# Table look-ups for small blocks 1, 3 and 5 as three-part bf16 matmuls, with the parts staged in the product ring

A Trainium2 kernel in raw Bass, reviewed for correctness before it was run.

## The reference

~~~python
import numpy as np
import jax
import jax.numpy as jnp
def _softmax(x, axis=-1):
    return jax.nn.softmax(x, axis=axis)
def _gelu(x):
    return jax.nn.gelu(x, approximate=True)
def _silu(x):
    return jax.nn.silu(x)
def _sigmoid(x):
    return jax.nn.sigmoid(x)
def _layernorm(x, axis=-1, eps=1e-05):
    m = jnp.mean(x, axis=axis, keepdims=True)
    v = jnp.var(x, axis=axis, keepdims=True)
    return (x - m) / jnp.sqrt(v + eps)
def _scatter_add(tgt, idx, src, axis=0):
    return tgt.at[idx].add(src)
def _segment_sum(src, seg, n):
    return jax.ops.segment_sum(src, seg, n)
kernel_name = 'mk_dlrm_tower_d1_rec_r8_503080'
def setup_inputs(seed: int=0):
    np.random.seed(seed)
    _w = jnp.asarray
    def _rec_inputs():
        import jax
        import jax.numpy as jnp
        _tk = jax.random.key(seed)
        dense_ctx = jax.random.normal(jax.random.fold_in(_tk, 190), (512, 16), jnp.float32)
        ids = jnp.stack([jax.random.randint(jax.random.fold_in(_tk, 200 + f), (512,), 0, v, jnp.int32) for f, v in enumerate([1000, 12500, 12500, 1000, 12500, 12500, 125000, 12500, 12500, 12500, 1000, 12500, 1250, 1000, 1250, 1250, 12500, 12500, 125000, 1000, 12500, 1250, 1000, 1000, 1250, 12500, 12500, 12500, 1000, 1000, 1250, 1000, 1250, 1000, 1000, 1000, 12500, 1250, 12500, 1000])], axis=1)
        tbl_0 = 0.05 * jax.random.normal(jax.random.fold_in(_tk, 500 + 0), (1000, 64), jnp.float32)
        tbl_1 = 0.05 * jax.random.normal(jax.random.fold_in(_tk, 500 + 1), (12500, 64), jnp.float32)
        tbl_2 = 0.05 * jax.random.normal(jax.random.fold_in(_tk, 500 + 2), (12500, 64), jnp.float32)
        tbl_3 = 0.05 * jax.random.normal(jax.random.fold_in(_tk, 500 + 3), (1000, 64), jnp.float32)
        tbl_4 = 0.05 * jax.random.normal(jax.random.fold_in(_tk, 500 + 4), (12500, 64), jnp.float32)
        tbl_5 = 0.05 * jax.random.normal(jax.random.fold_in(_tk, 500 + 5), (12500, 64), jnp.float32)
        tbl_6 = 0.05 * jax.random.normal(jax.random.fold_in(_tk, 500 + 6), (125000, 64), jnp.float32)
        tbl_7 = 0.05 * jax.random.normal(jax.random.fold_in(_tk, 500 + 7), (12500, 64), jnp.float32)
        tbl_8 = 0.05 * jax.random.normal(jax.random.fold_in(_tk, 500 + 8), (12500, 64), jnp.float32)
        tbl_9 = 0.05 * jax.random.normal(jax.random.fold_in(_tk, 500 + 9), (12500, 64), jnp.float32)
        tbl_10 = 0.05 * jax.random.normal(jax.random.fold_in(_tk, 500 + 10), (1000, 64), jnp.float32)
        tbl_11 = 0.05 * jax.random.normal(jax.random.fold_in(_tk, 500 + 11), (12500, 64), jnp.float32)
        tbl_12 = 0.05 * jax.random.normal(jax.random.fold_in(_tk, 500 + 12), (1250, 64), jnp.float32)
        tbl_13 = 0.05 * jax.random.normal(jax.random.fold_in(_tk, 500 + 13), (1000, 64), jnp.float32)
        tbl_14 = 0.05 * jax.random.normal(jax.random.fold_in(_tk, 500 + 14), (1250, 64), jnp.float32)
        tbl_15 = 0.05 * jax.random.normal(jax.random.fold_in(_tk, 500 + 15), (1250, 64), jnp.float32)
        tbl_16 = 0.05 * jax.random.normal(jax.random.fold_in(_tk, 500 + 16), (12500, 64), jnp.float32)
        tbl_17 = 0.05 * jax.random.normal(jax.random.fold_in(_tk, 500 + 17), (12500, 64), jnp.float32)
        tbl_18 = 0.05 * jax.random.normal(jax.random.fold_in(_tk, 500 + 18), (125000, 64), jnp.float32)
        tbl_19 = 0.05 * jax.random.normal(jax.random.fold_in(_tk, 500 + 19), (1000, 64), jnp.float32)
        tbl_20 = 0.05 * jax.random.normal(jax.random.fold_in(_tk, 500 + 20), (12500, 64), jnp.float32)
        tbl_21 = 0.05 * jax.random.normal(jax.random.fold_in(_tk, 500 + 21), (1250, 64), jnp.float32)
        tbl_22 = 0.05 * jax.random.normal(jax.random.fold_in(_tk, 500 + 22), (1000, 64), jnp.float32)
        tbl_23 = 0.05 * jax.random.normal(jax.random.fold_in(_tk, 500 + 23), (1000, 64), jnp.float32)
        tbl_24 = 0.05 * jax.random.normal(jax.random.fold_in(_tk, 500 + 24), (1250, 64), jnp.float32)
        tbl_25 = 0.05 * jax.random.normal(jax.random.fold_in(_tk, 500 + 25), (12500, 64), jnp.float32)
        tbl_26 = 0.05 * jax.random.normal(jax.random.fold_in(_tk, 500 + 26), (12500, 64), jnp.float32)
        tbl_27 = 0.05 * jax.random.normal(jax.random.fold_in(_tk, 500 + 27), (12500, 64), jnp.float32)
        tbl_28 = 0.05 * jax.random.normal(jax.random.fold_in(_tk, 500 + 28), (1000, 64), jnp.float32)
        tbl_29 = 0.05 * jax.random.normal(jax.random.fold_in(_tk, 500 + 29), (1000, 64), jnp.float32)
        tbl_30 = 0.05 * jax.random.normal(jax.random.fold_in(_tk, 500 + 30), (1250, 64), jnp.float32)
        tbl_31 = 0.05 * jax.random.normal(jax.random.fold_in(_tk, 500 + 31), (1000, 64), jnp.float32)
        tbl_32 = 0.05 * jax.random.normal(jax.random.fold_in(_tk, 500 + 32), (1250, 64), jnp.float32)
        tbl_33 = 0.05 * jax.random.normal(jax.random.fold_in(_tk, 500 + 33), (1000, 64), jnp.float32)
        tbl_34 = 0.05 * jax.random.normal(jax.random.fold_in(_tk, 500 + 34), (1000, 64), jnp.float32)
        tbl_35 = 0.05 * jax.random.normal(jax.random.fold_in(_tk, 500 + 35), (1000, 64), jnp.float32)
        tbl_36 = 0.05 * jax.random.normal(jax.random.fold_in(_tk, 500 + 36), (12500, 64), jnp.float32)
        tbl_37 = 0.05 * jax.random.normal(jax.random.fold_in(_tk, 500 + 37), (1250, 64), jnp.float32)
        tbl_38 = 0.05 * jax.random.normal(jax.random.fold_in(_tk, 500 + 38), (12500, 64), jnp.float32)
        tbl_39 = 0.05 * jax.random.normal(jax.random.fold_in(_tk, 500 + 39), (1000, 64), jnp.float32)
        _rk = jax.random.fold_in(_tk, 7)
        W_top1 = 0.0354441 * jax.random.normal(jax.random.fold_in(_tk, 801), (796, 512), jnp.float32)
        W_top2 = 0.0441942 * jax.random.normal(jax.random.fold_in(_tk, 802), (512, 256), jnp.float32)
        W_top3 = 0.0625 * jax.random.normal(jax.random.fold_in(_tk, 803), (256, 1), jnp.float32)
        b_top1 = jnp.zeros((512,), jnp.float32)
        b_top2 = jnp.zeros((256,), jnp.float32)
        return (dense_ctx, ids, tbl_0, tbl_1, tbl_2, tbl_3, tbl_4, tbl_5, tbl_6, tbl_7, tbl_8, tbl_9, tbl_10, tbl_11, tbl_12, tbl_13, tbl_14, tbl_15, tbl_16, tbl_17, tbl_18, tbl_19, tbl_20, tbl_21, tbl_22, tbl_23, tbl_24, tbl_25, tbl_26, tbl_27, tbl_28, tbl_29, tbl_30, tbl_31, tbl_32, tbl_33, tbl_34, tbl_35, tbl_36, tbl_37, tbl_38, tbl_39, W_top1, b_top1, W_top2, b_top2, W_top3)
    dense_ctx, ids, tbl_0, tbl_1, tbl_2, tbl_3, tbl_4, tbl_5, tbl_6, tbl_7, tbl_8, tbl_9, tbl_10, tbl_11, tbl_12, tbl_13, tbl_14, tbl_15, tbl_16, tbl_17, tbl_18, tbl_19, tbl_20, tbl_21, tbl_22, tbl_23, tbl_24, tbl_25, tbl_26, tbl_27, tbl_28, tbl_29, tbl_30, tbl_31, tbl_32, tbl_33, tbl_34, tbl_35, tbl_36, tbl_37, tbl_38, tbl_39, W_top1, b_top1, W_top2, b_top2, W_top3 = _rec_inputs()
    def _L0_rec_setup():
        import jax, jax.numpy as jnp
        import numpy as np
        def _pair_indices(num_fields):
            i_idx, j_idx = np.triu_indices(num_fields, k=1)
            return (jnp.asarray(i_idx), jnp.asarray(j_idx))
        key = jax.random.key(seed)
        k1, k2 = jax.random.split(key)
        B, F, D = (256, 40, 64)
        P = F * (F - 1) // 2
        x = jax.random.normal(k1, (B, F, D), dtype=jnp.float32)
        W = jax.random.normal(k2, (P, D, D), dtype=jnp.float32) * (1.0 / np.sqrt(D))
        return {'x': x, 'W': W}
    _L0_rec_all = _L0_rec_setup()
    _L0_rec_in = {k: v for k, v in _L0_rec_all.items() if k in ('W',)}
    del _L0_rec_all
    return {'dense_ctx': dense_ctx, 'ids': ids, 'tbl_0': tbl_0, 'tbl_1': tbl_1, 'tbl_2': tbl_2, 'tbl_3': tbl_3, 'tbl_4': tbl_4, 'tbl_5': tbl_5, 'tbl_6': tbl_6, 'tbl_7': tbl_7, 'tbl_8': tbl_8, 'tbl_9': tbl_9, 'tbl_10': tbl_10, 'tbl_11': tbl_11, 'tbl_12': tbl_12, 'tbl_13': tbl_13, 'tbl_14': tbl_14, 'tbl_15': tbl_15, 'tbl_16': tbl_16, 'tbl_17': tbl_17, 'tbl_18': tbl_18, 'tbl_19': tbl_19, 'tbl_20': tbl_20, 'tbl_21': tbl_21, 'tbl_22': tbl_22, 'tbl_23': tbl_23, 'tbl_24': tbl_24, 'tbl_25': tbl_25, 'tbl_26': tbl_26, 'tbl_27': tbl_27, 'tbl_28': tbl_28, 'tbl_29': tbl_29, 'tbl_30': tbl_30, 'tbl_31': tbl_31, 'tbl_32': tbl_32, 'tbl_33': tbl_33, 'tbl_34': tbl_34, 'tbl_35': tbl_35, 'tbl_36': tbl_36, 'tbl_37': tbl_37, 'tbl_38': tbl_38, 'tbl_39': tbl_39, 'W_top1': W_top1, 'b_top1': b_top1, 'W_top2': W_top2, 'b_top2': b_top2, 'W_top3': W_top3, 'L0_rec_W': _L0_rec_in['W']}
def reference(dense_ctx, ids, tbl_0, tbl_1, tbl_2, tbl_3, tbl_4, tbl_5, tbl_6, tbl_7, tbl_8, tbl_9, tbl_10, tbl_11, tbl_12, tbl_13, tbl_14, tbl_15, tbl_16, tbl_17, tbl_18, tbl_19, tbl_20, tbl_21, tbl_22, tbl_23, tbl_24, tbl_25, tbl_26, tbl_27, tbl_28, tbl_29, tbl_30, tbl_31, tbl_32, tbl_33, tbl_34, tbl_35, tbl_36, tbl_37, tbl_38, tbl_39, W_top1, b_top1, W_top2, b_top2, W_top3, L0_rec_W):
    import jax
    import jax.numpy as jnp
    def _L0_rec_ref(x, W):
        import jax, jax.numpy as jnp
        import numpy as np
        def _pair_indices(num_fields):
            i_idx, j_idx = np.triu_indices(num_fields, k=1)
            return (jnp.asarray(i_idx), jnp.asarray(j_idx))
        B, F, D = x.shape
        i_idx, j_idx = _pair_indices(F)
        vi = x[:, i_idx, :]
        vj = x[:, j_idx, :]
        viW = jnp.einsum('bpd,pde->bpe', vi, W)
        out = jnp.einsum('bpe,bpe->bp', viW, vj)
        return out
    e = jnp.stack([tbl_0[ids[:, 0]], tbl_1[ids[:, 1]], tbl_2[ids[:, 2]], tbl_3[ids[:, 3]], tbl_4[ids[:, 4]], tbl_5[ids[:, 5]], tbl_6[ids[:, 6]], tbl_7[ids[:, 7]], tbl_8[ids[:, 8]], tbl_9[ids[:, 9]], tbl_10[ids[:, 10]], tbl_11[ids[:, 11]], tbl_12[ids[:, 12]], tbl_13[ids[:, 13]], tbl_14[ids[:, 14]], tbl_15[ids[:, 15]], tbl_16[ids[:, 16]], tbl_17[ids[:, 17]], tbl_18[ids[:, 18]], tbl_19[ids[:, 19]], tbl_20[ids[:, 20]], tbl_21[ids[:, 21]], tbl_22[ids[:, 22]], tbl_23[ids[:, 23]], tbl_24[ids[:, 24]], tbl_25[ids[:, 25]], tbl_26[ids[:, 26]], tbl_27[ids[:, 27]], tbl_28[ids[:, 28]], tbl_29[ids[:, 29]], tbl_30[ids[:, 30]], tbl_31[ids[:, 31]], tbl_32[ids[:, 32]], tbl_33[ids[:, 33]], tbl_34[ids[:, 34]], tbl_35[ids[:, 35]], tbl_36[ids[:, 36]], tbl_37[ids[:, 37]], tbl_38[ids[:, 38]], tbl_39[ids[:, 39]]], axis=1)
    z = _L0_rec_ref(e, L0_rec_W)
    z = z.reshape(z.shape[0], -1)
    h = jnp.concatenate([z, dense_ctx], axis=1)
    h = jnp.maximum(h @ W_top1 + b_top1, 0.0)
    h = jnp.maximum(h @ W_top2 + b_top2, 0.0)
    y = h @ W_top3
    return y
_drawn_inputs = setup_inputs
def setup_inputs(seed=0):
    import zlib
    import numpy as np
    out = dict(_drawn_inputs(seed))
    spreads = {'b_top1': (0.0, 0.1), 'b_top2': (0.0, 0.1)}
    factors = {}
    for name, (base, spread) in spreads.items():
        noise = np.random.default_rng([zlib.crc32(name.encode()), seed]).standard_normal(out[name].shape)
        drawn = base * np.exp(spread * noise) if base else spread * noise
        out[name] = jnp.asarray(drawn.astype(out[name].dtype))
    for name, factor in factors.items():
        out[name] = (out[name] * factor).astype(out[name].dtype)
    return out
~~~

## The kernel before

This version passed the check below.

~~~python
from contextlib import ExitStack
import numpy as np
import concourse.bass as bass
from concourse import mybir
F32 = mybir.dt.float32
I32 = mybir.dt.int32
ALU = mybir.AluOpType
ACT = mybir.ActivationFunctionType
P = 128
B = 512
BT = B // P
F = 40
D = 64
NB = F // 2
DENSE = 16
H1, H2 = 512, 256
M1, M2 = H1 // P, H2 // P
NQ = NB // 2
SMALL = 1000
TC = -(-SMALL // P)
SMALL_BLOCKS = [0, 1, 3, 5]
NSM = len(SMALL_BLOCKS)
GATHERED = [k for k in range(NB) if k not in SMALL_BLOCKS]
LO, HI = 0, 1
def slots_in_order():
    slots = []
    for k in range(NB):
        slots += [("unit", k, q, h) for q in range(k // 2) for h in (LO, HI)]
        if k % 2:
            slots += [("cell", k, k // 2, 0), ("diag", k, k // 2, 0)]
    return slots
SLOTS = slots_in_order()
NS = len(SLOTS)
AT = {s: n for n, s in enumerate(SLOTS)}
FIRST_SLOT = [0] + [next(n for n, s in enumerate(SLOTS) if s[1] == k) for k in range(1, NB)]
QUAD_END = [AT["diag", 2 * m + 1, m, 0] for m in range(NQ)]
W_AT = {n: at for at, n in enumerate(n for n, s in enumerate(SLOTS) if s[0] != "diag")}
PIECE = 8
NP = -(-len(W_AT) // PIECE)
PIECE_LAST = [max(n for n, at in W_AT.items() if at // PIECE == q) for q in range(NP)]
RW = 5
FOLDED = {6: 3, 7: 4, 8: 6, 9: 9}
FOLDS_AFTER = [0] * 22 + [2, 2, 2, 2, 2, 3, 1, 3, 7, 0]
def batches_in_order():
    out = []
    for m in range(NQ):
        units = [(k, q) for k in (2 * m, 2 * m + 1) for q in range(m)]
        n = FOLDED.get(m, 0)
        for j in range(m):
            out.append(("units", m, units[2 * j:2 * j + 2], (j + 1) * n // m > j * n // m))
        out.append(("quad", m, [], False))
    return out
BATCHES = batches_in_order()
NBATCH = len(BATCHES)
FOLDS = [u for what, m, us, folded in BATCHES if folded for u in us]
PR, UR = 20, 3
GR, XR = 4, 4
OHR = 7
def outputs(b):
    what, m, units, folded = BATCHES[b]
    out = []
    for k, q in units:
        for a in range(2):
            halves = [(AT["unit", k, q, h], a) for h in ((LO,) if folded else (LO, HI))]
            out.append((halves, [(2 * k + a, 4 * q + f) for f in range(4)]))
    if what == "quad":
        for a in range(2):
            out.append(([(AT["cell", 2 * m + 1, m, 0], a)], [(4 * m + a, 4 * m + 2 + f) for f in range(2)]))
        out.append(([(AT["diag", 2 * m + 1, m, 0], 0)], [(4 * m + 2, 4 * m + 3), (4 * m, 4 * m + 1)]))
    return out
def places():
    out, bank, used = [], 0, [0] * 4
    for b in range(NBATCH):
        widths = [len(pairs) for _, pairs in outputs(b)]
        if any(u + w > 32 for u, w in zip(used, widths)):
            bank, used = bank + 1, [0] * 4
        out.append((bank, used[:len(widths)]))
        for g, w in enumerate(widths):
            used[g] += w
    return out
PLACES = places()
NZ = PLACES[-1][0] + 1
BANK_END = [max(b for b in range(NBATCH) if PLACES[b][0] == t) for t in range(NZ)]
OPENS = {(t, g): min(b for b in range(NBATCH) if PLACES[b][0] == t and len(PLACES[b][1]) > g)
         for t in range(NZ) for g in range(4)}
CLOSES = {(t, g): max(b for b in range(NBATCH) if PLACES[b][0] == t and len(PLACES[b][1]) > g)
          for t in range(NZ) for g in range(4)}
def batch_last(b):
    what, m, units, _ = BATCHES[b]
    return AT[("unit",) + tuple(units[-1]) + (HI,)] if units else QUAD_END[m]
SLOT_BATCH = {}
for _b in range(NBATCH):
    what, m, units, _ = BATCHES[_b]
    for _u in units:
        SLOT_BATCH[AT[("unit",) + _u + (LO,)]] = SLOT_BATCH[AT[("unit",) + _u + (HI,)]] = _b
    if what == "quad":
        SLOT_BATCH[QUAD_END[m] - 1] = SLOT_BATCH[QUAD_END[m]] = _b
def groups():
    out = []
    for b in range(NBATCH):
        if b and len(out[-1]) == 1 and PLACES[b][0] == PLACES[b - 1][0]:
            out[-1].append(b)
        else:
            out.append([b])
    return out
GROUPS = groups()
LAG = 3
FOLD_LAG = 10
def sum_slots():
    at = [max(batch_last(b) + (FOLD_LAG if BATCHES[b][3] else LAG) for b in g) for g in GROUPS]
    return [min(max(at[:n + 1]), NS) for n in range(len(GROUPS))]
SUM_SLOT = sum_slots()
def sum_slot(group):
    return SUM_SLOT[GROUPS.index(group)]
BANK_END_SLOT = [next(sum_slot(g) for g in GROUPS if b in g) for b in BANK_END]
DENSE_ROW = (NZ - 1) * P + P - DENSE
PRODS = [0]
for _s in SLOTS:
    PRODS.append(PRODS[-1] + (2 if _s[0] == "diag" else 1))
def item_slot(k):
    if k < 2:
        return 0
    return max(FIRST_SLOT[k] - (1 if k < 4 else 2), FIRST_SLOT[k - 1])
def look_up_slot(k):
    return 0 if k < 4 else item_slot(k) - 2
W1_AT = 12
WARM = 5
def program(nc, ids, ids_small, small, row_of, w_cell, w_diag, tables, w1, w2, w3, b1, b2, dense, ident, sel, sel4, out):
    with ExitStack() as ctx:
        def sb(name, shape, dt=F32):
            return ctx.enter_context(nc.sbuf_tensor(name, shape, dt))
        def psum(name, shape):
            return ctx.enter_context(nc.psum_tensor(name, shape, F32))
        def sem(name):
            return ctx.enter_context(nc.semaphore(name))
        ids_sb = sb("ids_sb", [P, BT, F], I32)
        gath = sb("gath", [P, GR, BT, 2, D])
        xt = sb("xt", [P, XR, B])
        xq = sb("xq", [P, NQ, 2, B])
        row_sb = sb("row_sb", [P, TC])
        w_ring = sb("w_ring", [P, RW, PIECE * P])
        wd_sb = sb("wd_sb", [P, NB // 2, D])
        prod = sb("prod", [P, PR, 2, B])
        ident_sb = sb("ident_sb", [P, P])
        sel_sb = sb("sel_sb", [P, 62])
        sel4_sb = sb("sel4_sb", [P, 60])
        w3_sb = sb("w3_sb", [P, M2])
        b1_sb = sb("b1_sb", [P, M1])
        b2_sb = sb("b2_sb", [P, M2])
        late = sb("late", [P, 2 * NZ * B + M1 * H2])
        one_hot = xq[:, NQ - OHR:NQ, :, :]
        z_sb = late[:, 0:NZ * B].rearrange("p (t n) -> p t n", n=B)
        w1_sb = late[:, NZ * B:2 * NZ * B].rearrange("p (t n) -> p t n", n=H1)
        w2_sb = late[:, 2 * NZ * B:].rearrange("p (t n) -> p t n", n=H2)
        small_sb = late[:, 0:2 * NSM * TC * D].rearrange("p (f c d) -> p f c d", c=TC, d=D)
        ids_bc = late[:, 2 * NSM * TC * D:2 * NSM * (TC * D + B)].bitcast(I32).rearrange("p (f n) -> p f n", n=B)
        h1_sb = prod[:, 0:2, :, :].rearrange("p a c n -> p (a c) n")
        h2_sb = prod[:, 2, :, :]
        y_sb = prod[0:1, 3, 0, :]
        zeros = prod[:, PR - 1, :, :]
        u = psum("u", [P, UR, 2, B])
        xp = psum("xp", [P, B])
        zp = psum("zp", [P, B])
        h1_ps = [u[:, (NS - 3 + m // 2) % UR, m % 2, :] for m in range(M1)]
        h2_ps, y_ps = u[:, (NS - 1) % UR, :, :], xp[0:1, :]
        warm_ready = sem("warm_ready")
        ids_in = sem("ids_in")
        row_in = sem("row_in")
        small_in = [sem(f"small_in{s}") for s in range(NSM)]
        small_first_in = sem("small_first_in")
        ids_bc_in = [sem(f"ids_bc_in{s}") for s in range(NSM)]
        ident_in = sem("ident_in")
        sel_in = sem("sel_in")
        diag_in = sem("diag_in")
        w_in = [sem(f"w_in{r}") for r in range(RW)]
        tower_in = sem("tower_in")
        gathered = [sem(f"gathered{r}") for r in range(GR)]
        hot_ready = sem("hot_ready")
        hot_used = sem("hot_used")
        item_done = sem("item_done")
        x_ready = sem("x_ready")
        xq_ready = sem("xq_ready")
        u_filled = sem("u_filled")
        prod_ready = sem("prod_ready")
        folded = sem("folded")
        summed = sem("summed")
        z_ready = sem("z_ready")
        h1_mm = sem("h1_mm")
        h1_act = sem("h1_act")
        h1_dve = sem("h1_dve")
        h2_mm = sem("h2_mm")
        h2_act = sem("h2_act")
        h2_dve = sem("h2_dve")
        y_mm = sem("y_mm")
        y_ready = sem("y_ready")
        stored = sem("stored")
        block = ctx.enter_context(nc.Block())
        @block.sync
        def _(sp):
            def load_small(s):
                sp.dma_start(ids_bc[:, 2 * s:2 * s + 2, :],
                             ids_small[:, 2 * s:2 * s + 2, :]).then_inc(ids_bc_in[s], 16)
                sp.dma_start(small_sb[:, 2 * s:2 * s + 2, :, :],
                             small[:, 2 * s:2 * s + 2, :, :]).then_inc(small_in[s], 16)
            def load_w(q):
                if q >= RW:
                    sp.wait_ge(u_filled, PIECE_LAST[q - RW] + 1)
                sp.dma_start(w_ring[:, q % RW, :], w_cell[q]).then_inc(w_in[q % RW], 16)
            sp.dma_start(ids_sb[:, :, :], ids).then_inc(ids_in, 16)
            sp.dma_start(ids_bc[:, 0:2, :], ids_small[:, 0:2, :]).then_inc(ids_bc_in[0], 16)
            sp.dma_start(small_sb[:, 0:2, 0:TC // 2, :], small[:, 0:2, 0:TC // 2, :]).then_inc(small_first_in, 16)
            sp.dma_start(small_sb[:, 0:2, TC // 2:TC, :], small[:, 0:2, TC // 2:TC, :]).then_inc(small_in[0], 16)
            sp.dma_start(ident_sb[:, :], ident).then_inc(ident_in, 16)
            load_small(1)
            load_w(0)
            sp.dma_start(sel_sb[:, :], sel).then_inc(sel_in, 16)
            sp.dma_start(sel4_sb[:, :], sel4).then_inc(sel_in, 16)
            sp.dma_start(wd_sb[:, :, :], w_diag).then_inc(diag_in, 16)
            sp.wait_ge(gathered[0], 16 * 2 * BT)
            load_small(2)
            for q in range(1, NP):
                g, half = 1 + (q - 1) // 2, (q - 1) % 2
                if g < len(GATHERED):
                    sp.wait_ge(gathered[g % GR], 16 * BT * (2 * (g // GR) + 1 + half))
                load_w(q)
                if q == 2:
                    load_small(3)
                if q == W1_AT:
                    sp.wait_ge(item_done, SMALL_BLOCKS[-1] + 1)
                    sp.dma_start(w1_sb, w1).then_inc(tower_in, 16)
                    sp.dma_start(w2_sb, w2).then_inc(tower_in, 16)
                    sp.dma_start(w3_sb[:, :], w3).then_inc(tower_in, 16)
                    sp.dma_start(b1_sb[:, :], b1).then_inc(tower_in, 16)
                    sp.dma_start(b2_sb[:, :], b2).then_inc(tower_in, 16)
                    sp.dma_start(z_sb[P - DENSE:P, NZ - 1, :], dense).then_inc(tower_in, 16)
            sp.wait_ge(y_ready, 1)
            sp.dma_start(out, y_sb).then_inc(stored, 16)
            sp.wait_ge(stored, 16)
        @block.gpsimd
        def _(pool):
            def gather(g, half):
                k = GATHERED[g]
                f = 2 * k + half
                if half == 0 and g:
                    pool.wait_ge(gathered[(g - 1) % GR], 16 * 2 * BT * ((g - 1) // GR + 1))
                if half == 0 and g >= GR:
                    pool.wait_ge(item_done, GATHERED[g - GR] + 1)
                if half and g:
                    pool.wait_ge(gathered[g % GR], 16 * BT * (2 * (g // GR) + 1))
                for t in range(BT):
                    pool.indirect_dma_start(
                        gath[:, g % GR, t, half, :], None, tables[f],
                        bass.IndirectOffsetOnAxis(ap=ids_sb[:, t, f:f + 1], axis=0),
                    ).then_inc(gathered[g % GR], 16)
            def fold(k, q):
                lo, hi = AT["unit", k, q, LO], AT["unit", k, q, HI]
                pool.wait_ge(prod_ready, PRODS[hi + 1])
                pool.tensor_tensor(prod[:, lo % PR, :, :], prod[:, lo % PR, :, :], prod[:, hi % PR, :, :],
                                   ALU.add).then_inc(folded, 1)
            pool.wait_ge(ids_in, 16)
            done = 0
            for g in range(len(GATHERED)):
                for half in range(2):
                    gather(g, half)
                    for k, q in FOLDS[done:done + FOLDS_AFTER[2 * g + half]]:
                        fold(k, q)
                    done += FOLDS_AFTER[2 * g + half]
            for k, q in FOLDS[done:]:
                fold(k, q)
        @block.scalar
        def _(act):
            act.dma_start(row_sb[:, :], row_of).then_inc(row_in, 16)
            def take_sums(t):
                act.wait_ge(summed, BANK_END[t] + 1)
                act.activation(z_sb[:, t, :], zp[:, :], ACT.Copy).then_inc(z_ready, 1)
            for k in range(NB):
                for t in range(NZ - 1):
                    if k and item_slot(k - 1) <= BANK_END_SLOT[t] < item_slot(k):
                        take_sums(t)
                act.wait_ge(item_done, k + 1)
                if k >= XR:
                    act.wait_ge(prod_ready, PRODS[QUAD_END[(k - XR) // 2] + 1])
                act.activation(xt[:, k % XR, :], xp[:, :], ACT.Copy).then_inc(x_ready, 1)
                act.wait_ge(x_ready, k + 1)
                for h in range(2):
                    for half in range(2):
                        to, of = 64 * (k % 2) + 32 * half, 64 * half + 32 * h
                        act.activation(xq[to:to + 32, k // 2, h, :], xt[of:of + 32, k % XR, :],
                                       ACT.Copy).then_inc(xq_ready, 1)
            for t in range(NZ - 1):
                if BANK_END_SLOT[t] >= item_slot(NB - 1):
                    take_sums(t)
            act.wait_ge(summed, NBATCH)
            act.activation(z_sb[0:P - DENSE, NZ - 1, :], zp[0:P - DENSE, :], ACT.Copy).then_inc(z_ready, 1)
            act.wait_ge(tower_in, 16 * 6)
            for m in range(0, M1, 2):
                act.wait_ge(h1_mm, m + 1)
                act.activation(h1_sb[:, m, :], h1_ps[m], ACT.Relu,
                               bias=b1_sb[:, m:m + 1]).then_inc(h1_act, 1)
            act.wait_ge(h2_mm, 1)
            act.activation(h2_sb[:, 0, :], h2_ps[:, 0, :], ACT.Relu,
                           bias=b2_sb[:, 0:1]).then_inc(h2_act, 1)
            act.wait_ge(y_mm, 1)
            act.activation(y_sb, y_ps, ACT.Copy).then_inc(y_ready, 1)
        @block.tensor
        def _(pe):
            def form_item(k):
                if k:
                    pe.wait_ge(x_ready, k)
                if k in GATHERED:
                    g = GATHERED.index(k)
                    pe.wait_ge(ident_in, 16)
                    pe.wait_ge(gathered[g % GR], 16 * 2 * BT * (g // GR + 1))
                    for t in range(BT):
                        rows = gath[:, g % GR, t, :, :].rearrange("p a d -> p (a d)")
                        mm = pe.transpose(xp[:, t * P:(t + 1) * P], rows, ident_sb[:, :])
                    mm.then_inc(item_done, 1)
                    return
                s = SMALL_BLOCKS.index(k)
                if s == 0:
                    pe.wait_ge(small_first_in, 16)
                else:
                    pe.wait_ge(small_in[s], 16)
                for c in range(TC):
                    if s == 0 and c == TC // 2:
                        pe.wait_ge(small_in[0], 16)
                    pe.wait_ge(hot_ready, TC * s + c + 1)
                    for half in range(2):
                        mm = pe.matmul(xp[half * D:half * D + D, :], small_sb[:, 2 * s + half, c, :],
                                       one_hot[:, (TC * s + c) % OHR, half, :], start=c == 0, stop=c == TC - 1)
                    if c < TC - 1:
                        mm.then_inc(hot_used, 1)
                mm.then_inc(item_done, 1)
            def fill(n):
                what, k, m, h = SLOTS[n]
                if n >= UR:
                    pe.wait_ge(prod_ready, PRODS[n - UR + 1])
                if what == "diag":
                    pe.wait_ge(diag_in, 16)
                    pe.wait_ge(x_ready, k + 1)
                    pe.matmul(u[D:P, n % UR, 0, :], wd_sb[0:D, m, :], xt[0:D, (k - 1) % XR, :], start=True, stop=True)
                    pe.matmul(u[0:D, n % UR, 1, :], wd_sb[D:P, m, :], xt[D:P, k % XR, :],
                              start=True, stop=True).then_inc(u_filled, 1)
                    return
                q, at = divmod(W_AT[n], PIECE)
                if at == 0:
                    pe.wait_ge(w_in[q % RW], 16 * (q // RW + 1))
                moving = k if what == "unit" else k - 1
                if n in FIRST_SLOT:
                    pe.wait_ge(x_ready, moving + 1)
                for a in range(2):
                    rows = slice(a * D, a * D + D)
                    mm = pe.matmul(u[:, n % UR, a, :], w_ring[rows, q % RW, at * P:(at + 1) * P],
                                   xt[rows, moving % XR, :], start=True, stop=True)
                mm.then_inc(u_filled, 1)
            def sum_batch(b):
                what, m, units, is_folded = BATCHES[b]
                bank, rows = PLACES[b]
                if bank > 0 and b == BANK_END[bank - 1] + 1:
                    pe.wait_ge(z_ready, bank)
                if b == 0:
                    pe.wait_ge(sel_in, 32)
                pe.wait_ge(prod_ready, PRODS[batch_last(b) + 1])
                if is_folded:
                    pe.wait_ge(folded, FOLDS.index(units[-1]) + 1)
                outs = outputs(b)
                rounds = len(outs[0][0])
                for r in range(rounds):
                    for g, (halves, pairs) in enumerate(outs):
                        n, a = halves[r]
                        s = rows[g]
                        column = sel4_sb[:, 28 - s:60 - s] if len(pairs) == 4 else sel_sb[:, 30 - s:62 - s]
                        mm = pe.matmul(zp[32 * g:32 * g + 32, :], column, prod[:, n % PR, a, :],
                                       start=r == 0 and b == OPENS[bank, g],
                                       stop=r == rounds - 1 and b == CLOSES[bank, g])
                mm.then_inc(summed, 1)
            def top_tile(t):
                pe.wait_ge(z_ready, t + 1)
                for m in range(M1):
                    if t == 0:
                        pe.wait_ge(prod_ready, PRODS[NS - 2 + m // 2])
                    mm = pe.matmul(h1_ps[m], w1_sb[:, t, m * P:(m + 1) * P], z_sb[:, t, :],
                                   start=t == 0, stop=t == NZ - 1)
                    if t == NZ - 1:
                        mm.then_inc(h1_mm, 1)
            pe.wait_ge(warm_ready, 1)
            for _ in range(WARM):
                pe.matmul(u[:, 0, 0, :], zeros[:, 0, 0:P], zeros[:, 1, :], start=True, stop=True)
            for n in range(NS):
                for k in range(NB):
                    if item_slot(k) == n:
                        form_item(k)
                fill(n)
                for group in GROUPS:
                    if sum_slot(group) == n:
                        for b in group:
                            sum_batch(b)
            pe.wait_ge(tower_in, 16 * 6)
            for t in range(NZ - 2):
                top_tile(t)
            for group in GROUPS:
                if sum_slot(group) == NS:
                    for b in group:
                        sum_batch(b)
            for t in range(NZ - 2, NZ):
                top_tile(t)
            for t in range(M1):
                if t % 2 == 0:
                    pe.wait_ge(h1_act, t // 2 + 1)
                else:
                    pe.wait_ge(h1_dve, t // 2 + 1)
                for m in range(M2):
                    mm = pe.matmul(h2_ps[:, m, :], w2_sb[:, t, m * P:(m + 1) * P], h1_sb[:, t, :],
                                   start=t == 0, stop=t == M1 - 1)
                    if t == M1 - 1:
                        mm.then_inc(h2_mm, 1)
            pe.wait_ge(h2_act, 1)
            pe.matmul(y_ps, w3_sb[:, 0:1], h2_sb[:, 0, :], start=True, stop=False)
            pe.wait_ge(h2_dve, 1)
            pe.matmul(y_ps, w3_sb[:, 1:2], h2_sb[:, 1, :], start=False, stop=True).then_inc(y_mm, 1)
        @block.vector
        def _(dve):
            def look_up(s):
                for c in range(TC):
                    h = TC * s + c
                    if h >= OHR:
                        s0, c0 = divmod(h - OHR, TC)
                        if c0 == TC - 1:
                            dve.wait_ge(item_done, SMALL_BLOCKS[s0] + 1)
                        else:
                            dve.wait_ge(hot_used, (TC - 1) * s0 + c0 + 1)
                    if c == 0:
                        dve.wait_ge(ids_bc_in[s], 16)
                    dve.tensor_scalar(one_hot[:, h % OHR, :, :], ids_bc[:, 2 * s:2 * s + 2, :], row_sb[:, c:c + 1],
                                      None, ALU.is_equal).then_inc(hot_ready, 1)
            def multiply(n):
                what, k, m, h = SLOTS[n]
                dve.wait_ge(u_filled, n + 1)
                if n >= PR:
                    dve.wait_ge(summed, SLOT_BATCH[n - PR] + 1)
                if what == "diag":
                    dve.tensor_tensor(prod[D:P, n % PR, 0, :], u[D:P, n % UR, 0, :], xt[D:P, (k - 1) % XR, :],
                                      ALU.mult).then_inc(prod_ready, 1)
                    dve.tensor_tensor(prod[0:D, n % PR, 0, :], u[0:D, n % UR, 1, :], xt[0:D, k % XR, :],
                                      ALU.mult).then_inc(prod_ready, 1)
                    return
                if what == "unit":
                    if k == 2 * m + 2:
                        dve.wait_ge(xq_ready, 8 * (m + 1))
                    x = xq[:, m, h, :]
                else:
                    dve.wait_ge(x_ready, k + 1)
                    x = xt[:, k % XR, :]
                x = x.unsqueeze(1).broadcast_to([P, 2, B])
                dve.tensor_tensor(prod[:, n % PR, :, :], u[:, n % UR, :, :], x, ALU.mult).then_inc(prod_ready, 1)
            dve.memset(zeros, 0.0).then_inc(warm_ready, 1)
            dve.wait_ge(row_in, 16)
            for n in range(NS):
                for s, k in enumerate(SMALL_BLOCKS):
                    if look_up_slot(k) == n:
                        look_up(s)
                multiply(n)
            dve.wait_ge(tower_in, 16 * 6)
            for m in range(1, M1, 2):
                dve.wait_ge(h1_mm, m + 1)
                dve.tensor_scalar(h1_sb[:, m, :], h1_ps[m], b1_sb[:, m:m + 1], 0.0,
                                  ALU.add, ALU.max).then_inc(h1_dve, 1)
            dve.wait_ge(h2_mm, 2)
            dve.tensor_scalar(h2_sb[:, 1, :], h2_ps[:, 1, :], b2_sb[:, 1:2], 0.0,
                              ALU.add, ALU.max).then_inc(h2_dve, 1)
def pair_number(order, i, j):
    a, b = sorted((order[i], order[j]))
    return a * F - a * (a + 1) // 2 + b - a - 1, order[i] > order[j]
def pair_weight(w, order, i, j):
    n, swapped = pair_number(order, i, j)
    return w[n].T if swapped else w[n]
def cell_weights(w, order):
    got = np.zeros((NP, P, PIECE, P), w.dtype)
    for n, at in W_AT.items():
        what, k, m, h = SLOTS[n]
        for a in range(2):
            to = got[at // PIECE, a * D:a * D + D, at % PIECE]
            if what == "unit":
                for f in range(4):
                    to[:, 32 * f:32 * f + 32] = pair_weight(w, order, 2 * k + a, 4 * m + f)[:, 32 * h:32 * h + 32]
            else:
                for half in range(2):
                    to[:, half * D:half * D + D] = pair_weight(w, order, 4 * m + a, 4 * m + 2 + half)
    return got.reshape(NP, P, PIECE * P)
def diag_weights(w, order):
    got = np.zeros((P, NB // 2, D), w.dtype)
    for m in range(NB // 2):
        got[:D, m] = pair_weight(w, order, 4 * m, 4 * m + 1)
        got[D:, m] = pair_weight(w, order, 4 * m + 3, 4 * m + 2)
    return got
def top_rows(w, order):
    got = np.zeros((NZ * P, w.shape[1]), w.dtype)
    for b in range(NBATCH):
        bank, rows = PLACES[b]
        for g, (_, pairs) in enumerate(outputs(b)):
            for c, pair in enumerate(pairs):
                got[bank * P + 32 * g + rows[g] + c] = w[pair_number(order, *pair)[0]]
    got[DENSE_ROW:DENSE_ROW + DENSE] = w[F * (F - 1) // 2:]
    return tiles(got)
def tiles(w):
    return np.ascontiguousarray(w.reshape(-1, P, w.shape[1]).transpose(1, 0, 2))
def kernel(**inputs):
    import concourse.bacc as bacc
    from concourse.bass_utils import run_bass_kernel_spmd
    x = {name: np.asarray(a) for name, a in inputs.items()}
    sel = np.zeros((P, 62), np.float32)
    sel[:D, 30] = 1
    sel[D:, 31] = 1
    sel4 = np.zeros((P, 60), np.float32)
    for f in range(4):
        sel4[32 * f:32 * f + 32, 28 + f] = 1
    small_fields = [2 * k + half for k in SMALL_BLOCKS for half in range(2)]
    sizes = [x[f"tbl_{f}"].shape[0] for f in range(F)]
    first = [f for f in range(F) if sizes[f] == SMALL][:2 * NSM]
    rest = iter([f for f in range(F) if f not in first])
    order = [first[small_fields.index(f)] if f in small_fields else next(rest) for f in range(F)]
    ids = x["ids"][:, order]
    small = np.zeros((2 * NSM, TC * P, D), np.float32)
    for n, f in enumerate(first):
        small[n, :SMALL] = x[f"tbl_{f}"]
    data = {
        "ids": np.ascontiguousarray(ids.reshape(BT, P, F).transpose(1, 0, 2)),
        "ids_small": np.ascontiguousarray(ids[:, small_fields].T),
        "small": np.ascontiguousarray(small.reshape(2 * NSM, TC, P, D).transpose(2, 0, 1, 3)),
        "row_of": np.arange(TC * P, dtype=np.float32).reshape(TC, P).T.copy(),
        "w_cell": cell_weights(x["L0_rec_W"], order),
        "w_diag": diag_weights(x["L0_rec_W"], order),
        "w_top1": top_rows(x["W_top1"], order),
        "w_top2": tiles(x["W_top2"]),
        "w_top3": np.ascontiguousarray(x["W_top3"].reshape(M2, P).T),
        "b_top1": np.ascontiguousarray(x["b_top1"].reshape(M1, P).T),
        "b_top2": np.ascontiguousarray(x["b_top2"].reshape(M2, P).T),
        "dense": np.ascontiguousarray(x["dense_ctx"].T),
        "ident": np.eye(P, dtype=np.float32),
        "sel": sel,
        "sel4": sel4,
    }
    for f in order:
        if f not in first:
            data[f"tbl_{f}"] = x[f"tbl_{f}"]
    nc = bacc.Bacc("TRN2", target_bir_lowering=False, num_devices=1)
    arrays, aps = {}, {}
    for name, a in data.items():
        arrays[f"in_{name}"] = a
        aps[name] = nc.dram_tensor(f"in_{name}", a.shape, mybir.dt.from_np(a.dtype), kind="ExternalInput").ap()
    out = nc.dram_tensor("y", (B, 1), F32, kind="ExternalOutput").ap()
    ids_small = aps["ids_small"].unsqueeze(0).broadcast_to([P, 2 * NSM, B])
    program(nc, aps["ids"], ids_small, aps["small"], aps["row_of"],
            [aps["w_cell"][q] for q in range(NP)], aps["w_diag"], [aps.get(f"tbl_{f}") for f in order],
            aps["w_top1"], aps["w_top2"], aps["w_top3"], aps["b_top1"], aps["b_top2"], aps["dense"],
            aps["ident"], aps["sel"], aps["sel4"], out.rearrange("b o -> o b"))
    return run_bass_kernel_spmd(nc, [arrays], core_ids=[0]).results[0]["y"]
~~~

## The change

The one-hot look-ups of small blocks 1, 3 and 5 move from fp32 matmuls to bf16. Each fp32 table is cut into three bf16 parts (high, middle, low) whose sum gives back the fp32 value, and all three accumulate into the same PSUM output against a bf16 one-hot. ScalarE makes the first two parts, and VectorE makes the remainders and the third. The parts live in product-ring slots that the multiplies have not reached yet, so no SBUF is added; block 0 stays in fp32.

~~~diff
--- before.py
+++ after.py
@@ -2,8 +2,9 @@
 import numpy as np
 import concourse.bass as bass
 from concourse import mybir
 F32 = mybir.dt.float32
+BF16 = mybir.dt.bfloat16
 I32 = mybir.dt.int32
 ALU = mybir.AluOpType
 ACT = mybir.ActivationFunctionType
 P = 128
@@ -54,8 +55,10 @@
 NBATCH = len(BATCHES)
 FOLDS = [u for what, m, us, folded in BATCHES if folded for u in us]
 PR, UR = 20, 3
 GR, XR = 4, 4
+PARTS = 3
+CUT_AT = {0: 1, 1: 2, 5: 3}
 OHR = 7
 def outputs(b):
     what, m, units, folded = BATCHES[b]
     out = []
@@ -148,8 +151,12 @@
         b1_sb = sb("b1_sb", [P, M1])
         b2_sb = sb("b2_sb", [P, M2])
         late = sb("late", [P, 2 * NZ * B + M1 * H2])
         one_hot = xq[:, NQ - OHR:NQ, :, :]
+        one_hot16 = one_hot.bitcast(BF16)
+        parts = [None] + [prod[:, PR - 2 - 2 * s:PR - 2 * s, :, :].rearrange("p a c n -> p (a c n)").bitcast(BF16)
+                          [:, 0:PARTS * 2 * TC * D].rearrange("p (t f c d) -> p t f c d", t=PARTS, f=2, c=TC)
+                          for s in range(1, NSM)]
         z_sb = late[:, 0:NZ * B].rearrange("p (t n) -> p t n", n=B)
         w1_sb = late[:, NZ * B:2 * NZ * B].rearrange("p (t n) -> p t n", n=H1)
         w2_sb = late[:, 2 * NZ * B:].rearrange("p (t n) -> p t n", n=H2)
         small_sb = late[:, 0:2 * NSM * TC * D].rearrange("p (f c d) -> p f c d", c=TC, d=D)
@@ -174,8 +181,12 @@
         diag_in = sem("diag_in")
         w_in = [sem(f"w_in{r}") for r in range(RW)]
         tower_in = sem("tower_in")
         gathered = [sem(f"gathered{r}") for r in range(GR)]
+        hi_ready = sem("hi_ready")
+        mid_ready = sem("mid_ready")
+        lo_ready = sem("lo_ready")
+        rest_ready = sem("rest_ready")
         hot_ready = sem("hot_ready")
         hot_used = sem("hot_used")
         item_done = sem("item_done")
         x_ready = sem("x_ready")
@@ -272,9 +283,17 @@
             act.dma_start(row_sb[:, :], row_of).then_inc(row_in, 16)
             def take_sums(t):
                 act.wait_ge(summed, BANK_END[t] + 1)
                 act.activation(z_sb[:, t, :], zp[:, :], ACT.Copy).then_inc(z_ready, 1)
+            def cut(s):
+                of = small_sb[:, 2 * s:2 * s + 2, :, :]
+                act.wait_ge(small_in[s], 16)
+                act.activation(parts[s][:, 0, :, :, :], of, ACT.Copy).then_inc(hi_ready, 1)
+                act.wait_ge(rest_ready, s)
+                act.activation(parts[s][:, 1, :, :, :], of, ACT.Copy).then_inc(mid_ready, 1)
             for k in range(NB):
+                if k in CUT_AT:
+                    cut(CUT_AT[k])
                 for t in range(NZ - 1):
                     if k and item_slot(k - 1) <= BANK_END_SLOT[t] < item_slot(k):
                         take_sums(t)
                 act.wait_ge(item_done, k + 1)
@@ -319,16 +338,20 @@
                 s = SMALL_BLOCKS.index(k)
                 if s == 0:
                     pe.wait_ge(small_first_in, 16)
                 else:
-                    pe.wait_ge(small_in[s], 16)
+                    pe.wait_ge(lo_ready, s)
                 for c in range(TC):
                     if s == 0 and c == TC // 2:
                         pe.wait_ge(small_in[0], 16)
                     pe.wait_ge(hot_ready, TC * s + c + 1)
-                    for half in range(2):
-                        mm = pe.matmul(xp[half * D:half * D + D, :], small_sb[:, 2 * s + half, c, :],
-                                       one_hot[:, (TC * s + c) % OHR, half, :], start=c == 0, stop=c == TC - 1)
+                    h = (TC * s + c) % OHR
+                    for part in range(PARTS if s else 1):
+                        for half in range(2):
+                            table = parts[s][:, part, half, c, :] if s else small_sb[:, half, c, :]
+                            rows = one_hot16[:, h, half, 0:B] if s else one_hot[:, h, half, :]
+                            mm = pe.matmul(xp[half * D:half * D + D, :], table, rows, start=c == 0 and part == 0,
+                                           stop=c == TC - 1 and (part == PARTS - 1 or not s))
                     if c < TC - 1:
                         mm.then_inc(hot_used, 1)
                 mm.then_inc(item_done, 1)
             def fill(n):
@@ -420,9 +443,17 @@
             pe.matmul(y_ps, w3_sb[:, 1:2], h2_sb[:, 1, :], start=False, stop=True).then_inc(y_mm, 1)
         @block.vector
         def _(dve):
             def look_up(s):
+                of = small_sb[:, 2 * s:2 * s + 2, :, :]
+                if s:
+                    dve.wait_ge(hi_ready, s)
+                    dve.tensor_tensor(of, of, parts[s][:, 0, :, :, :], ALU.subtract).then_inc(rest_ready, 1)
                 for c in range(TC):
+                    if s and c == 2:
+                        dve.wait_ge(mid_ready, s)
+                        dve.tensor_tensor(parts[s][:, 2, :, :, :], of, parts[s][:, 1, :, :, :],
+                                          ALU.subtract).then_inc(lo_ready, 1)
                     h = TC * s + c
                     if h >= OHR:
                         s0, c0 = divmod(h - OHR, TC)
                         if c0 == TC - 1:
@@ -430,9 +461,10 @@
                         else:
                             dve.wait_ge(hot_used, (TC - 1) * s0 + c0 + 1)
                     if c == 0:
                         dve.wait_ge(ids_bc_in[s], 16)
-                    dve.tensor_scalar(one_hot[:, h % OHR, :, :], ids_bc[:, 2 * s:2 * s + 2, :], row_sb[:, c:c + 1],
+                    to = one_hot16[:, h % OHR, :, 0:B] if s else one_hot[:, h % OHR, :, :]
+                    dve.tensor_scalar(to, ids_bc[:, 2 * s:2 * s + 2, :], row_sb[:, c:c + 1],
                                       None, ALU.is_equal).then_inc(hot_ready, 1)
             def multiply(n):
                 what, k, m, h = SLOTS[n]
                 dve.wait_ge(u_filled, n + 1)
~~~

## The check

The check is the build for the chip, then a run in the instruction-level simulator with its race detector on. The run must end, and the outputs must be finite and agree with the reference within bounds. The ways it can end:

A. it passes
B. a data race: two accesses to the same memory (SBUF, PSUM or DRAM) that nothing orders, a PSUM bank conflict among them
C. a semaphore race: a wait that different increments can meet, or an increment or clear that is not ordered with a wait and can change what the wait sees
D. deadlock or hang: instructions wait on each other for ever, whether the build finds the cycle, the simulator stops, or the run times out
E. NaN or inf turns up in an output or on the way
F. wrong values: finite, but they differ from the reference by more than the check allows
G. a read of memory that was never written or still holds another tile's data, or an access out of bounds
H. the build refuses the kernel: no space, an operand or instruction that the hardware rules do not allow, or a check of the builder such as low-precision accumulation
I. the chip stops the program with an error

## The review, before the run

**Product ring shared with `parts`.** This place has the most to lose.
- `parts[s]` takes `prod` slots 16–17, 14–15 and 12–13 for s = 1, 2, 3. Two slots hold 4096 bf16 values and 3072 are used. `zeros` is slot 19, so there is no overlap.
- The first multiply into the region is n = 12. It waits `u_filled` ≥ 13, which `fill(12)` gives.
- The last reader, `form_item(5)`, runs at PE slot `item_slot(5)` = max(12-2, 8) = 10, ahead of `fill(12)` on the same engine.
- ScalarE's writes are ordered before VectorE's later writes by `hi_ready` and `mid_ready`.

**The cut chain on `small_sb`.**
- ScalarE waits `small_in[s]`, reads `of` and increments `hi_ready`. VectorE waits for that before overwriting `of` in place.
- ScalarE waits `rest_ready` before it reads the remainder.
- VectorE's third part reads `of`, which VectorE itself wrote. The `mid_ready` wait orders this, because ScalarE waited on `rest_ready` first.
- PE waits `lo_ready` ≥ s, which follows both other parts. Each new semaphore has one producing engine and counts 1, 2, 3 in order.

**Deadlock.** VectorE runs look-ups 0, 1 and 2 before `multiply(0)`.
- Cut 1 precedes ScalarE's k = 0 wait. It needs `rest_ready` 1, so VectorE must finish look-up 0. Its h = 7 needs only `hot_used` ≥ 1 from `form_item(0)`, which does not depend on what ScalarE does from cut 1 on.
- In look-up 1, c = 0 and 1 need `hot_used` 2 and 3, both from block 0. Then c = 2 releases `lo_ready` 1. Its h = 15 needs `hot_used` 8, from `form_item(1)` c = 0. That needs `x_ready` 1, which ScalarE gives before cut 2.
- Look-up 2 needs `hot_used` 9 and 10 before its `lo_ready`; both come from block 1. Its h = 23 needs 15, from `form_item(3)` c = 0. PE gets there after `fill(2)`, with no multiply needed.
- Look-up 3 sits before `multiply(8)`. Cut 3 follows the evacuation of item 4, formed at PE slot 6. `fill(5)` before it needs only multiplies 0–2. Its h = 31 needs `hot_used` 22, from `form_item(5)` at slot 10. `fill(9)` needs multiplies 0–6, and the first sum group, at slot 8, needs 0–5. All are done by then.
- `small_in[2]` follows the first gather, and `small_in[3]` follows the second. Neither gather waits on compute.

**One-hot ring.** `one_hot16` uses the first 1024 bytes of each 2048-byte half. The producer writes `0:B` and PE reads `0:B`. The reuse waits are unchanged, and `hot_used` is still one per chunk except a table's last, on the last of six matmuls. ScalarE overwrites this part of `xq` from k = 6, after `item_done` 7.

**Reuse of `late`.** `w1`, `w2` and `dense` wait `item_done` ≥ 6. `form_item(5)` waits `lo_ready` 3 and every `hot_ready`, so VectorE's and ScalarE's reads of `small_sb` and `ids_bc` are covered transitively. The `z_sb` writes come much later, through `summed`.

**PSUM.** `start` fires once per half, on c = 0 and part 0, and the halves lie in different quadrants. The Trainium skill's PSUM page says a start clears bits over the bank in the written quadrants only, so half 1's start leaves half 0 alone. `stop` fires on the last part of c = 7. `xp` reuse still waits `x_ready`.

**Numerics.** The first remainder is exact in fp32, and three bf16 parts hold the 24-bit mantissa. For each output one row matches; the other products are zero. The fp32 accumulation of high, middle and low should restore the table value.

**Build rules.** Both matmul operands are bf16 and the output is fp32. The subtractions mix fp32 and bf16 inputs, which VectorE converts on read. The patterns are contiguous, with three free dimensions and the same start partition.

**Least trust.** `.bitcast(BF16)` must double the last dimension of an access pattern. If it did not, `[:, 0:PARTS * 2 * TC * D]` would exceed 2048 and the build would refuse it. The earlier code only bitcasts at equal size, so this rests on the builder.

Chances: A 84%, B 4%, C 1%, D 2%, E 1%, F 2%, G 1%, H 5%, I 0%.

Forecast: A

## The result

The version passed the check. It also gave the right result on a Trainium2 chip.

## An earlier try

An earlier version of this change failed with a semaphore race:

~~~text
SemaphoreRace: Activation (I-675) increments semaphore 125:part_ready from 3 to 4 and is not ordered after PE (I-890)'s wait for it >= 3, which can be met by DVE (I-2298) (incremented it to 3) and also by this update: on hardware the wait may pass after either.
~~~

From that version to this one:

~~~diff
--- before.py
+++ after.py
@@ -57,6 +57,7 @@
 PR, UR = 20, 3
 GR, XR = 4, 4
 PARTS = 3
+CUT_AT = {0: 1, 1: 2, 5: 3}
 OHR = 7
 def outputs(b):
     what, m, units, folded = BATCHES[b]
@@ -181,7 +182,9 @@
         w_in = [sem(f"w_in{r}") for r in range(RW)]
         tower_in = sem("tower_in")
         gathered = [sem(f"gathered{r}") for r in range(GR)]
-        part_ready = sem("part_ready")
+        hi_ready = sem("hi_ready")
+        mid_ready = sem("mid_ready")
+        lo_ready = sem("lo_ready")
         rest_ready = sem("rest_ready")
         hot_ready = sem("hot_ready")
         hot_used = sem("hot_used")
@@ -284,12 +287,12 @@
             def cut(s):
                 of = small_sb[:, 2 * s:2 * s + 2, :, :]
                 act.wait_ge(small_in[s], 16)
-                act.activation(parts[s][:, 0, :, :, :], of, ACT.Copy).then_inc(part_ready, 1)
+                act.activation(parts[s][:, 0, :, :, :], of, ACT.Copy).then_inc(hi_ready, 1)
                 act.wait_ge(rest_ready, s)
-                act.activation(parts[s][:, 1, :, :, :], of, ACT.Copy).then_inc(part_ready, 1)
+                act.activation(parts[s][:, 1, :, :, :], of, ACT.Copy).then_inc(mid_ready, 1)
             for k in range(NB):
-                if k < NSM - 1:
-                    cut(k + 1)
+                if k in CUT_AT:
+                    cut(CUT_AT[k])
                 for t in range(NZ - 1):
                     if k and item_slot(k - 1) <= BANK_END_SLOT[t] < item_slot(k):
                         take_sums(t)
@@ -336,7 +339,7 @@
                 if s == 0:
                     pe.wait_ge(small_first_in, 16)
                 else:
-                    pe.wait_ge(part_ready, 3 * s)
+                    pe.wait_ge(lo_ready, s)
                 for c in range(TC):
                     if s == 0 and c == TC // 2:
                         pe.wait_ge(small_in[0], 16)
@@ -443,13 +446,13 @@
             def look_up(s):
                 of = small_sb[:, 2 * s:2 * s + 2, :, :]
                 if s:
-                    dve.wait_ge(part_ready, 3 * s - 2)
+                    dve.wait_ge(hi_ready, s)
                     dve.tensor_tensor(of, of, parts[s][:, 0, :, :, :], ALU.subtract).then_inc(rest_ready, 1)
                 for c in range(TC):
                     if s and c == 2:
-                        dve.wait_ge(part_ready, 3 * s - 1)
+                        dve.wait_ge(mid_ready, s)
                         dve.tensor_tensor(parts[s][:, 2, :, :, :], of, parts[s][:, 1, :, :, :],
-                                          ALU.subtract).then_inc(part_ready, 1)
+                                          ALU.subtract).then_inc(lo_ready, 1)
                     h = TC * s + c
                     if h >= OHR:
                         s0, c0 = divmod(h - OHR, TC)
~~~

## Which parts matter

Each of these was run through the same check:

- the change without its part at lines 276 to 323 (from `for k in range(NB):`) of the kernel before: deadlocked ("DeadlockException: Deadlock detected! / simulate(): machine quiescent with 53 timeline(s) still parked — deadlock: /   core 0 I-2279: parked on SemWait { wait: SyncWait { sync_type: semaphore, id: 125, ant_name: Some("hi_ready"), wait_mode: sem_ge_imm, wait_value: Some(1), wait_reg: None }, receive_overhead_ns: 7 }")
- the change without its part at lines 328 to 330 (from `for half in range(2):`) of the kernel before: gave wrong values ("output 0 (512, 1): relative error 5.732e-02 (under 2e-2 is asked for); farthest at (56, 0): 0.03357018530368805 for 0.015205439180135727")

## Why

**Semaphores, decided by a run.** The earlier version counted all three stages of a cut in one semaphore. ScalarE raised it for the high part and the middle part, VectorE raised it for the low part, and PE waited `pe.wait_ge(part_ready, 3 * s)`.

For table 1 that wait is 3. After the first cut ScalarE evacuates item 0 and goes on to `cut(2)`, whose first increment does not wait for VectorE's low part of table 1. If it arrives first, the count goes from 2 to 3 while the low part is still missing. The tool named this pair: VectorE raising the count to 3, and ScalarE's update that is not ordered after PE's wait.

Now `hi_ready` and `mid_ready` are raised only by ScalarE, and `lo_ready` and `rest_ready` only by VectorE. `pe.wait_ge(lo_ready, s)` can be met only by VectorE's s-th low part. That part comes after `dve.wait_ge(mid_ready, s)`, so it covers the other two.

**Where the cuts stand in ScalarE's program.** The earlier version also called the cuts at k = 0, 1 and 2. Read in code order, the third would have closed a cycle.
- ScalarE in `cut(3)` waits for `rest_ready` 3 before it evacuates item 2, which is its third `x_ready`.
- VectorE gives `rest_ready` 3 in `look_up(3)`, before `multiply(8)` but after `multiply(2)`.
- `multiply(2)` waits for `fill(2)`, and `fill(2)` waits for `x_ready` 3.

No run shows that cycle: the earlier version's run reported the semaphore race. `CUT_AT = {0: 1, 1: 2, 5: 3}` places the third cut after item 4 is evacuated, and multiplies 0 to 7 need no evacuation after item 3's (PE also forms item 4, ahead of `fill(6)`, but that needs only `x_ready` 4 and its gather).

**Where the low part stands in VectorE's program.** It is made at `if s and c == 2:`, inside the chunk loop. The last chunk of table 1 is h = 15 and needs `hot_used` 8. PE gives that after the first chunk of `form_item(1)`, which itself waits for `lo_ready` 1. Making the low part after the loop would have VectorE waiting on PE and PE on VectorE (not run).

**Parts in the product ring.** `parts` 1, 2 and 3 lie in slots 16–17, 14–15 and 12–13. The last reader, `form_item(5)`, runs at PE slot 10. The first overwriter, `multiply(12)`, waits for `fill(12)`, which comes later on PE. Slots 8 and 9 would not do for `parts[3]`: their multiplies are released before PE finishes `form_item(5)` (not run).

**The remainder in place.** `dve.tensor_tensor(of, of, parts[s][:, 0, :, :, :], ALU.subtract)` destroys the fp32 table. ScalarE has already read it (`hi_ready`), and PE no longer reads `small_sb` for s ≥ 1. Later loads into `late` wait for `item_done` 6, which follows `lo_ready` 3.

**Numbers.** Each remainder is taken from the rounded part itself, so a rounding in one part is carried into the next. Three 8-bit significands cover fp32's 24 bits.

**Runs with a part left out.** Without the part from `for k in range(NB):`, the run parked on `hi_ready` ≥ 1. Only `cut` raises that semaphore, and VectorE waits for it at the head of `look_up(1)`. Without the new matmul loop the result was wrong, with a relative error of 5.732e-02. The old loop reads fp32 words where bf16 one-hots now lie, against a table already reduced to its remainder.

**Not settled.** The bound of 2e-2 does not show that three parts are needed; two parts, or one, were not run. No run isolates PE's `lo_ready` wait, since the left-out part that contains it also removes the `cut` calls.

## On a chip

A simulator pass would leave open whether silicon clears accumulate bits only in the quadrants that a starting matmul writes, on which the two halves sharing one bank of `xp` depend; the Trainium skill's PSUM page states this as measured on trn2. This version also gave the right result on a Trainium2 chip, though one right run does not prove every ordering.

## The review in hindsight

The forecast was right. The step that decided it is "Each new semaphore has one producing engine and counts 1, 2, 3 in order", since the earlier try failed on exactly that property.

The deadlock walk carried as much weight. It placed cut 3 after "the evacuation of item 4" and saw that "c = 2 releases `lo_ready` 1" before the wait at h = 15. Those are two placements on which progress depends.

The place named as least trusted, the widening `.bitcast(BF16)`, was left to the builder, and the build accepted it. In the numerics the review argued that the sum restores the table value. With a relative error under 2e-2 asked for, the pass does not test that claim closely.

## What to carry to other kernels

When several engines hand stages of one job to each other, give each stage a semaphore that one engine alone raises. With a shared count, the next job's early increment can stand in for this job's late one.

When a blocking handshake is inserted into an engine's loop, list what that engine still owes the others at that point, and check that the partner can reach its half without it. When an operand changes dtype in a shared buffer, change writer and reader together; the run that kept the old reader ended with finite, wrong numbers.
